# A change to a kernel

A Trainium2 kernel in raw Bass. Each change is traced through the code before it is run; then its result is given, and at the end why.

## The inputs

From the reference program:

~~~python
kernel_name = 'mk_gnn_resnorm_d1_gnn_r8_60a69c'
_drawn_inputs = setup_inputs
def setup_inputs(seed: int=0):
    np.random.seed(seed)
    _w = jnp.asarray
    def _rec_inputs():
        import jax
        import jax.numpy as jnp
        _gk = jax.random.key(seed)
        x = -0.000202 + 1 * jax.random.normal(jax.random.fold_in(_gk, 1), (6250, 128), jnp.float32)
        _s = jax.random.randint(jax.random.fold_in(_gk, 2), (100000,), 0, 6250, jnp.int32)
        _d = jax.random.randint(jax.random.fold_in(_gk, 3), (100000,), 0, 6250, jnp.int32)
        _loop = jnp.arange(6250, dtype=jnp.int32)
        src = jnp.concatenate([_s, _d, _loop])
        dst = jnp.concatenate([_d, _s, _loop])
        _o = jnp.argsort(dst, stable=True)
        src = src[_o]
        dst = dst[_o]
        edge_attr_128 = -8.16379e-05 + 0.999858 * jax.random.normal(jax.random.fold_in(_gk, 12), (206250, 128), jnp.float32)
        return (x, src, dst, edge_attr_128)
    x, src, dst, edge_attr_128 = _rec_inputs()
    def _L0_gnn_setup():
        import jax, jax.numpy as jnp
        import numpy as np
        N_NODES = 6250
        N_EDGES = 100000
        D_FEAT = 128
        N_HEADS = 4
        HEAD_DIM = 32
        def mish(x):
            return x * jnp.tanh(jax.nn.softplus(x))
        key = jax.random.key(seed)
        ks = jax.random.split(key, 12)
        s = 1.0 / np.sqrt(D_FEAT)
        return {'nodes': jax.random.normal(ks[0], (N_NODES, D_FEAT), jnp.float32), 'edges': jax.random.normal(ks[1], (N_EDGES, D_FEAT), jnp.float32), 'Ws_k': jax.random.normal(ks[2], (D_FEAT, N_HEADS, HEAD_DIM), jnp.float32) * s, 'Ws_b': jnp.zeros((N_HEADS, HEAD_DIM), jnp.float32), 'Wr_k': jax.random.normal(ks[3], (D_FEAT, N_HEADS, HEAD_DIM), jnp.float32) * s, 'Wr_b': jnp.zeros((N_HEADS, HEAD_DIM), jnp.float32), 'We_k': jax.random.normal(ks[4], (D_FEAT, N_HEADS, HEAD_DIM), jnp.float32) * s, 'We_b': jnp.zeros((N_HEADS, HEAD_DIM), jnp.float32), 'attn_w': jax.random.normal(ks[5], (HEAD_DIM, 1), jnp.float32) / np.sqrt(HEAD_DIM), 'attn_b': jnp.zeros((1,), jnp.float32), 'senders': jax.random.randint(ks[6], (N_EDGES,), 0, N_NODES, jnp.int32), 'receivers': jax.random.randint(ks[7], (N_EDGES,), 0, N_NODES, jnp.int32)}
    _L0_gnn_all = _L0_gnn_setup()
    _L0_gnn_in = {k: v for k, v in _L0_gnn_all.items() if k in ('Ws_k', 'Ws_b', 'Wr_k', 'Wr_b', 'We_k', 'We_b', 'attn_w', 'attn_b')}
    del _L0_gnn_all
    return {'x': x, 'src': src, 'dst': dst, 'edge_attr_128': edge_attr_128, 'L0_gnn_Ws_k': _L0_gnn_in['Ws_k'], 'L0_gnn_Ws_b': _L0_gnn_in['Ws_b'], 'L0_gnn_Wr_k': _L0_gnn_in['Wr_k'], 'L0_gnn_Wr_b': _L0_gnn_in['Wr_b'], 'L0_gnn_We_k': _L0_gnn_in['We_k'], 'L0_gnn_We_b': _L0_gnn_in['We_b'], 'L0_gnn_attn_w': _L0_gnn_in['attn_w'], 'L0_gnn_attn_b': _L0_gnn_in['attn_b']}
def setup_inputs(seed=0):
    import zlib
    import numpy as np
    out = dict(_drawn_inputs(seed))
    spreads = {'L0_gnn_Ws_b': (0.0, 0.1), 'L0_gnn_Wr_b': (0.0, 0.539), 'L0_gnn_We_b': (0.0, 0.1)}
    factors = {}
    for name, (base, spread) in spreads.items():
        noise = np.random.default_rng([zlib.crc32(name.encode()), seed]).standard_normal(out[name].shape)
        drawn = base * np.exp(spread * noise) if base else spread * noise
        out[name] = jnp.asarray(drawn.astype(out[name].dtype))
    for name, factor in factors.items():
        out[name] = (out[name] * factor).astype(out[name].dtype)
    return out
~~~

## The kernel

This version passes the check below. Parts that the changes do not touch are left out, as marked.

~~~python
from contextlib import ExitStack
import concourse.bass as bass
from concourse import mybir
F32 = mybir.dt.float32
I32 = mybir.dt.int32
BF16 = mybir.dt.bfloat16
ALU = mybir.AluOpType
ACT = mybir.ActivationFunctionType
AX = mybir.AxisListType
P = 128
D = 128
H = 4
HD = D // H
T = 32
CAP = P * T
GT = 4
GROUPS = [(a, GT) for a in range(0, T, GT)]
NG = len(GROUPS)
ZC = D + H
NT = 4
GN = 125
FAR = 2.0 ** 100
TINY = 1e-30
EPS = 1e-5
PREP = 6
AHEAD = 4
SEG_A, SEG_B, SEG_C = 3, 3, 5
ENDS_READ = 2
SEG = SEG_A + SEG_B + SEG_C
FA = 9
FIN_READ = 5
FIN = FA + 1
MSG_NEXT = {4: [0, 1], 5: [2], 6: [3], 7: [4]}
MSG_LAST = {0: [5], 1: [6], 2: [7]}
SUM_NEXT = {5: [0], 6: [1], 7: [2, 3]}
SUM_LAST = {0: [4], 1: [5], 2: [6], 3: [7]}
NCONST = 3
NLATER = 10
VCONST = 12
IOTAS = 11
SEARCH = 3
FLAG = 3
X_LOADS = [(0, 4), (4, 12), (12, 24), (24, 36), (36, 50)]
TABLE_STORES = [(0, 16), (16, 32), (32, 44), (44, 50)]
XR_STORES = [(0, 28), (28, 50)]
ROW_PARTS = [(0, 112), (112, GN)]
LN2 = 0.6931471805599453
ZMAX = 20.0
def gat_kernel(nc, x, src, dst, edges, ws_k, ws_b, wr_k, wr_b, we_k, we_b, attn_w, attn_b, out):
    N = x.shape[0]
    E = edges.shape[0]
    W = -(-E // (CAP - 50))
    S = -(-E // W)
    M = CAP - S
    J = N // GN
    EP = E // GN
    assert N == J * GN and E == GN * EP and W % 2 == 1 and W > 6 and N > 2 * P
    assert X_LOADS[-1][1] == J and TABLE_STORES[-1][1] == J and XR_STORES[-1][1] == J
    BATCHES = [(a, min(GT, J - a)) for a in range(0, J, GT)]
    NB = len(BATCHES)
    ctx = ExitStack()
    with ctx:
        def sb(name, shape, dt=F32):
            return ctx.enter_context(nc.sbuf_tensor(name, shape, dt))
        def sem(name):
            return ctx.enter_context(nc.semaphore(name))
        xs_dram = nc.dram_tensor("xs_table", [N, D], F32).ap()
        xr_dram = nc.dram_tensor("xr_table", [N, D], F32).ap()
        max_dram = nc.dram_tensor("max_table", [N + GN, H], F32).ap()
        acc_dram = nc.dram_tensor("acc_table", [N + GN, ZC], F32).ap()
        z_dram = nc.dram_tensor("z_rows", [E, D], F32).ap()
        logit_dram = nc.dram_tensor("logit_rows", [E, H], F32).ap()
        edge_buf = sb("edge_buf", [P, 2, T, D])
        gath = sb("gath", [P, 2, T, D])
        Z = sb("Z", [P, 2, T * ZC])
        Zv = Z[:, :, :].rearrange("p b (t c) -> p b t c", c=ZC)
        onehot = sb("onehot", [P, 2, T * P])
        OHv = onehot[:, :, :].rearrange("p b (t n) -> p b t n", n=P)
        xT_all = sb("xT_all", [P, J, GN])
        xr_buf = sb("xr_buf", [P, 2, D])
        xr_in = sb("xr_in", [P, 2, D])
        tbuf = sb("tbuf", [P, NT, GT * D])
        edgeT = sb("edgeT", [P, 2, GT, P])
        onehotT = sb("onehotT", [P, 2, GT, P])
        src_i = sb("src_i", [P, 2, T], I32)
        dst_i = sb("dst_i", [P, 2, T], I32)
# ... lines 87 to 115 left out
        own = sb("own", [P, 1])
        ident = sb("ident", [P, P])
        ident_half = sb("ident_half", [P, P], BF16)
        attn_cols = sb("attn_cols", [P, H])
# ... lines 120 to 129 left out
        c_one = sb("c_one", [P, 1])
        c_ln2 = sb("c_ln2", [P, 1])
        c_eps = sb("c_eps", [P, 1])
        ones = sb("ones", [P, 1])
# ... lines 134 to 137 left out
        att = sb("att", [P, D])
        att2 = sb("att2", [P, D])
        rcv = sb("rcv", [P, D])
        y = sb("y", [P, D])
        stats = sb("stats", [P, 6])
        mv = sb("mv", [P, 2])
        lnv = sb("lnv", [P, 1])
        rstd = sb("rstd", [P, 1])
        y_out = sb("y_out", [P, 2, D])
        counts = sb("counts", [GN, 2])
        next_first = sb("next_first", [GN, 1], I32)
        flag_f = sb("flag_f", [1, 1])
        flag_i = sb("flag_i", [1, 1], I32)
        g_small = sb("g_small", [GN, 64])
        g_index = sb("g_index", [GN, 1], I32)
        g_iota = sb("g_iota", [GN, 2], I32)
        g_down_i = sb("g_down_i", [GN, GN], I32)
        flatZ = Z[:, :, :].rearrange("p b f -> p (b f)")
        x_all = flatZ[0:GN, 0:J * D].rearrange("p (j d) -> p j d", d=D)
        xr_stage = x_all
        dst_all = flatZ[0:GN, J * D:J * D + EP].bitcast(I32)
        flatOH = onehot[:, :, :].rearrange("p b f -> p (b f)")
        xs_stage = flatOH[0:GN, 0:J * D].rearrange("p (j d) -> p j d", d=D)
        fall = gath[0:GN, 1, :, :].rearrange("p t d -> p (t d)")[:, 0:EP - 1]
        def ps(name, shape):
            return ctx.enter_context(nc.psum_tensor(name, shape, F32))
        ps_edgeT = ps("ps_edgeT", [P, GT, P])
        ps_onehotT = ps("ps_onehotT", [P, GT, P])
        ps_z = [ps(f"ps_z{i}", [P, GT, D]) for i in range(2)]
        ps_ratio = ps("ps_ratio", [P, GT * D])
        ps_sum = ps("ps_sum", [P, 512])
        ps_dve = ps("ps_dve", [P, 512])
        attn_row = ps_dve[:, 0:D]
        local = ps_dve[:, D:D + 2 * T].rearrange("p (b t) -> p b t", t=T)
        weight = ps_dve[:, D + 2 * T:D + 2 * T + T * H].rearrange("p (t h) -> p t h", h=H)
        ps_ends = ps("ps_ends", [P, 512])
        def halves(ap):
            return ap.bitcast(BF16)[:, 1::2]
        s_const = sem("s_const")
        s_later = sem("s_later")
        s_xall = [sem(f"s_xall{i}") for i in range(len(X_LOADS))]
        s_dall = sem("s_dall")
        s_pool = sem("s_pool")
        s_vconst = sem("s_vconst")
        s_xT_ps = sem("s_xT_ps")
        s_xT = sem("s_xT")
        s_xs_ps = sem("s_xs_ps")
        s_xs = sem("s_xs")
        s_wr = sem("s_wr")
        s_table = sem("s_table")
        s_xrtable = sem("s_xrtable")
        s_base_in = sem("s_base_in")
        s_base = sem("s_base")
        s_base_ps = sem("s_base_ps")
        base_ready = sem("base_ready")
        s_shift = sem("s_shift")
        moved_ps = sem("moved_ps")
        s_search = sem("s_search")
        s_count = sem("s_count")
        s_row = sem("s_row")
        s_flag = sem("s_flag")
        s_sorted_done = sem("s_sorted_done")
        g_init = sem("g_init")
        g_made = sem("g_made")
        g_load = [[sem(f"g_load{c}{k}") for k in range(3)] for c in "ABC"]
# ... lines 203 to 217 left out
        onehot_ready = sem("onehot_ready")
        edgeT_ps = sem("edgeT_ps")
        onehotT_ps = sem("onehotT_ps")
        edgeT_ready = sem("edgeT_ready")
        onehotT_ready = sem("onehotT_ready")
        z_ps = sem("z_ps")
        z_ready = sem("z_ready")
# ... lines 225 to 227 left out
        ln_done = sem("ln_done")
        ratio_ready = sem("ratio_ready")
        mish_ready = sem("mish_ready")
        scored = sem("scored")
        logit_ready = sem("logit_ready")
# ... lines 233 to 245 left out
        past_max, past_w = sem("past_max"), sem("past_w")
        def at(w, g):
            return w * NG + g + 1
        def wait(eng, s, value):
            if not isinstance(value, int) or value > 0:
                eng.wait_ge(s, value)
        def wait_apart(eng, s, value, past):
            eng.wait_ge(s, value)
            eng.sem_inc(past, 1)
        def there(w):
            return not isinstance(w, int) or 0 <= w < W
        def after(w, b, g):
            return (w, b, g + 1) if g + 1 < NG else (w + 1, 1 - b, 0)
        def two_after(w, b, g):
            return after(*after(w, b, g))
        def before(w, b, g):
            return (w, b, g - 1) if g else (w - 1, 1 - b, NG - 1)
        def run(eng, window):
            window(0, 0, 0)
            window(1, 1, 0)
            with eng.Fori(1, W // 2) as i:
                window(i * 2, 0, i)
                window(i * 2 + 1, 1, i)
            window(W - 1, 0, W // 2)
            window(W, 1, W // 2)
            window(W + 1, 0, W // 2 + 1)
        GTILES = E // GN
        g_edge = edge_buf[0:GN, 0, 0, :]
        g_xs = gath[0:GN, 0, 0, :]
        g_xr = gath[0:GN, 0, 1, :]
        g_x = gath[0:GN, 0, 2, :]
        g_acc = gath[0:GN, 0, 3:5, :].rearrange("p t d -> p (t d)")[:, 0:ZC]
        g_new = gath[0:GN, 0, 5:7, :].rearrange("p t d -> p (t d)")[:, 0:ZC]
        g_z = Z[0:GN, 0, 0:D]
        g_msg = Z[0:GN, 0, D:D + ZC]
        g_t = tbuf[0:GN, 0, 0:D]
        g_edgeT = edgeT[:, 0, 0, 0:GN]
        g_same = OHv[0:GN, 0, 0, 0:GN]
        g_bar = OHv[0:GN, 0, 1, 0:GN]
        g_down = OHv[0:GN, 0, 2, 0:GN]
        g_rank = OHv[0:GN, 0, 3, 0:GN]
        g_dst_wide = OHv[0:GN, 0, 4, 0:GN]
        g_logit_wide = OHv[0:GN, 0, 5:9, 0:GN]
        g_barred = OHv[0:GN, 0, 9:13, 0:GN]
        g_fill = OHv[0:GN, 0, 13:17, :].rearrange("p t n -> p (t n)")
        g_src = src_i[0:GN, 0, 0:1]
        g_dst = dst_i[0:GN, 0, 0:1]
        g_den, g_has, g_rden = den[0:GN, :], has[0:GN, :], rden[0:GN, :]
        g_att, g_att2, g_rcv, g_y = att[0:GN, :], att2[0:GN, :], rcv[0:GN, :], y[0:GN, :]
        g_stats, g_mv, g_lnv, g_rstd = stats[0:GN, :], mv[0:GN, :], lnv[0:GN, :], rstd[0:GN, :]
        g_out = y_out[0:GN, 0, :]
        col = lambda a, n: g_small[:, a:a + n]
        g_dstf, g_self, g_trash, g_lead, g_first, g_move, g_moved = [col(c, 1) for c in range(7)]
        g_logit, g_max, g_tmax, g_newmax, g_shift, g_w, g_sum_w = [col(8 + H * c, H) for c in range(7)]
        p_edge = ps_edgeT[:, 0, 0:GN]
        p_z = ps_z[0][0:GN, 0, :]
        p_dst = ps_z[1][0:GN, 0, 0:GN]
        p_logit = ps_onehotT[0:GN, :, 0:GN]
        p_sum = ps_sum[0:GN, 0:ZC]
        KD = [21, 14, 10]
        KA = [5, 1, 2]
        KP = [3, 2, 0]
        def general(eng, path):
            eng.wait_ge(s_flag, FLAG)
            flag = eng.value_load(flag_i[0:1, 0:1], min_val=0, max_val=E)
            with eng.If(flag > 0):
                eng.wait_ge(s_sorted_done, 1)
                path(eng)
        def rows(table, i):
            return table[bass.ds(i * GN, GN), :]
        def general_sp(sp):
            past = lambda s, value: wait_apart(sp, s, value, past_sp)
            sp.wait_ge(g_made, 5)
            for w in range(J + 1):
                sp.dma_start(rows(max_dram, w), g_fill[:, 0:H]).then_inc(g_init, 16)
                sp.dma_start(rows(acc_dram, w), g_fill[:, H:H + ZC]).then_inc(g_init, 16)
            sp.wait_ge(g_init, 16 * (2 * J + 2))
            with sp.Fori(0, GTILES) as i:
                sp.dma_start(g_edge, rows(edges, i)).then_inc(g_load[0][0], 16)
                sp.dma_start(g_src, src[bass.ds(i * GN, GN)].unsqueeze(1)).then_inc(g_load[0][1], 16)
                sp.dma_start(g_dst, dst[bass.ds(i * GN, GN)].unsqueeze(1)).then_inc(g_load[0][2], 16)
# ... lines 327 to 366 left out
        def general_pe(pe):
            unit = ident[0:GN, 0:GN]
            with pe.Fori(0, GTILES) as i:
                pe.wait_ge(g_load[0][0], i * 16 + 16)
                nc.tensor.transpose(p_edge, g_edge, unit).then_inc(g_pe[0], 1)
                pe.wait_ge(g_act[0], i * KA[0] + 1)
                nc.tensor.matmul(p_z, g_edgeT, we_sb[:, :], start=True, stop=True).then_inc(g_pe[0], 1)
                pe.wait_ge(g_dve[0], i * KD[0] + 11)
                nc.tensor.matmul(p_dst, g_dst_wide, unit, start=True, stop=True)
                for h in range(H):
                    last = nc.tensor.matmul(p_logit[:, h, :], g_logit_wide[:, h, :], unit, start=True, stop=True)
                last.then_inc(g_pe[0], 1)
            with pe.Fori(0, GTILES) as i:
                pe.wait_ge(g_dve[1], i * KD[1] + 2)
                nc.tensor.matmul(p_dst, g_dst_wide, unit, start=True, stop=True).then_inc(g_pe[1], 1)
                pe.wait_ge(g_dve[1], i * KD[1] + 13)
                nc.tensor.matmul(p_sum, g_same, g_msg, start=True, stop=True).then_inc(g_pe[1], 1)
        def general_act(act):
            with act.Fori(0, GTILES) as i:
                act.wait_ge(g_pe[0], i * KP[0] + 1)
                nc.scalar.copy(g_edgeT, p_edge).then_inc(g_act[0], 1)
                act.wait_ge(g_dve[0], i * KD[0] + 5)
                for k, (f, bias, scale) in enumerate(((ACT.Exp, 0.0, 1.0), (ACT.Square, c_one[0:GN, 0:1], 1.0),
                                                      (ACT.Ln, c_one[0:GN, 0:1], 1.0),
                                                      (ACT.Exp, c_ln2[0:GN, 0:1], -1.0))):
                    nc.scalar.activation(g_t, g_t, f, bias=bias, scale=scale).then_inc(g_act[0], 1)
                    act.wait_ge(g_act[0], i * KA[0] + 2 + k)
            with act.Fori(0, GTILES) as i:
                act.wait_ge(g_dve[1], i * KD[1] + 12)
                nc.scalar.activation(g_w, g_shift, ACT.Exp).then_inc(g_act[1], 1)
            with act.Fori(0, J) as i:
                act.wait_ge(g_dve[2], i * KD[2] + 9)
                nc.scalar.activation(g_lnv, mv[0:GN, 1:2], ACT.Ln, bias=c_eps[0:GN, 0:1]).then_inc(g_act[2], 1)
                act.wait_ge(g_act[2], i * KA[2] + 1)
                nc.scalar.activation(g_rstd, g_lnv, ACT.Exp, scale=-0.5).then_inc(g_act[2], 1)
        def general_dve(dve):
            V = nc.vector
            def stepper(c, i):
                done = [0]
                def step(instruction):
                    instruction.then_inc(g_dve[c], 1)
                    done[0] += 1
                    if done[0] < KD[c]:
                        wait_apart(dve, g_dve[c], i * KD[c] + done[0], past_dve)
                    return done[0]
                return step
            def widen_receivers(step):
                step(V.tensor_copy(g_dstf, g_dst))
                step(V.tensor_copy(g_dst_wide, g_dstf.to_broadcast([GN, GN])))
            def find_same(step):
                step(V.tensor_scalar(g_same, p_dst, g_dstf, None, ALU.is_equal))
                step(V.tensor_tensor(g_rank, g_same, g_down, ALU.mult))
                step(V.tensor_reduce(g_lead, g_rank, AX.X, ALU.max))
                step(V.tensor_tensor(g_first, g_lead, g_self, ALU.is_equal))
                step(V.tensor_tensor(g_move, g_dstf, g_trash, ALU.subtract))
                step(V.tensor_tensor(g_moved, g_move, g_first, ALU.mult))
                step(V.tensor_tensor(g_index[:, :], g_moved, g_trash, ALU.add))
            heads = lambda ap: ap.rearrange("p (h d) -> p h d", h=H)
            wide = lambda ap: ap.unsqueeze(2).to_broadcast([GN, H, HD])
            V.memset(g_fill[:, 0:H], -FAR).then_inc(g_made, 1)
            V.memset(g_fill[:, H:H + ZC], 0.0).then_inc(g_made, 1)
            dve.wait_ge(g_made, 5)
            V.tensor_copy(g_self, g_iota[:, 0:1]).then_inc(g_made, 1)
# ... lines 430 to 458 left out
            with dve.Fori(0, GTILES) as i:
# ... lines 460 to 465 left out
                for landed in g_gath[1]:
                    dve.wait_ge(landed, i * 16 + 16)
                step(V.tensor_copy(g_newmax, g_max))
                step(V.tensor_copy(g_new, g_acc))
                step(V.tensor_tensor(g_shift, g_logit, g_newmax, ALU.subtract))
                dve.wait_ge(g_act[1], i * KA[1] + 1)
                V.tensor_copy(g_msg[:, D:ZC], g_w).then_inc(past_w, 1)
                wait_apart(dve, past_w, i + 1, past_dve)
                step(V.tensor_tensor(heads(g_msg[:, 0:D]), heads(g_z), wide(g_w), ALU.mult))
                dve.wait_ge(g_pe[1], i * KP[1] + 2)
                step(V.tensor_tensor(g_new, g_new, p_sum, ALU.add))
            with dve.Fori(0, J) as i:
                step = stepper(2, i)
                for landed in g_load[2]:
                    dve.wait_ge(landed, i * 16 + 16)
                step(V.tensor_scalar(g_den, g_acc[:, D:ZC], TINY, None, ALU.max))
                step(V.tensor_scalar(g_has, g_acc[:, D:ZC], 0.0, None, ALU.is_gt))
                step(V.reciprocal(g_rden, g_den))
                step(V.tensor_tensor(heads(g_att), heads(g_acc[:, 0:D]), wide(g_rden), ALU.mult))
                step(V.tensor_tensor(heads(g_rcv), heads(g_xr), wide(g_has), ALU.mult))
                step(V.tensor_tensor(g_att2, g_att, g_rcv, ALU.subtract))
                step(V.tensor_tensor(g_y, g_att2, g_x, ALU.add))
                step(V.bn_stats(g_stats, g_y))
                step(V.bn_aggr(g_mv, g_stats))
                dve.wait_ge(g_act[2], i * KA[2] + 2)
                step(V.tensor_scalar(g_out, g_y, mv[0:GN, 0:1], rstd[0:GN, 0:1], ALU.subtract, ALU.mult))
        xT_ps = [ps_edgeT, ps_onehotT]
        xs_ps = ps_z
        block = ctx.enter_context(nc.Block())
        @block.sync
        def _(sp):
            def load_edges(b, start):
                sp.dma_start(edge_buf[:, b, :, :],
                             edges[bass.ds(start, CAP), :].rearrange("(p t) d -> p t d", t=T))\
                    .then_inc(edge_landed[b], 16)
            def load_senders(b, start):
                sp.dma_start(src_i[:, b, :], src[bass.ds(start, CAP)].rearrange("(p t) -> p t", t=T))\
                    .then_inc(src_landed[b], 16)
            def next_senders(b, rounds, start):
                for g, (_, n) in enumerate(GROUPS):
                    sp.wait_ge(gath_landed[b][g], rounds * (16 * n))
                load_senders(b, start)
            def load_receiver_indices(b, start):
                sp.dma_start(dst_i[:, b, :], dst[bass.ds(start, CAP)].rearrange("(p t) -> p t", t=T))\
                    .then_inc(dst_landed[b], 16)
            def first_row(w):
                return sp.value_load(base_i[0:1, bass.ds(w, 1)], min_val=0, max_val=N - P)
            def load_receivers(b, row):
                sp.dma_start(xr_buf[:, b, :], xr_dram[bass.ds(row, P), :]).then_inc(xr_landed[b], 16)
            def load_own(b, row):
                sp.dma_start(xr_in[:, b, :], xr_dram[bass.ds(row, P), :]).then_inc(own_xr_landed[b], 16)
                sp.dma_start(x_in[:, b, :], x[bass.ds(row, P), :]).then_inc(x_landed[b], 16)
            def store(w, b, row):
                wait_apart(sp, fin, w * FIN + FIN, past_sp)
                wait_apart(sp, stored, w * 16 + 17, past_sp)
                sp.dma_start(out[bass.ds(row, P), :], y_out[:, b, :]).then_inc(stored, 16)
            def load(w, b, start):
                wait_apart(sp, edgeT_ps, at(w - 2, NG - 1), past_sp)
                load_edges(b, start)
                wait_apart(sp, z_ready, at(w - 2, NG - 1), past_sp)
                load_receivers(b, first_row(w))
                wait_apart(sp, prep, (w - 1) * PREP, past_sp)
                load_receiver_indices(b, start)
            def finish(w, b):
                store(w, b, first_row(w))
                load_own(b, first_row(w + 2))
            sp.sem_inc(stored, 17)
            xw = x.rearrange("(p j) d -> p j d", j=J)
            for c, (a, z) in enumerate(X_LOADS):
                for lo, hi in ROW_PARTS:
                    sp.dma_start(x_all[lo:hi, a:z, :], xw[lo:hi, a:z, :]).then_inc(s_xall[c], 16)
            load_edges(0, 0)
            def store_columns(table, stage, a, z, landed):
                tw = table.rearrange("(p j) d -> p j d", j=J)
                for lo, hi in ROW_PARTS:
                    sp.dma_start(tw[lo:hi, a:z, :], stage[lo:hi, a:z, :]).then_inc(landed, 16)
            for a, z in TABLE_STORES:
                sp.wait_ge(s_xs, -(-z // GT))
                store_columns(xs_dram, xs_stage, a, z, s_table)
            by_part = dst.rearrange("(p j) -> p j", j=EP)
# ... lines 546 to 550 left out
            for a, z in XR_STORES:
                sp.wait_ge(s_xs, NB + -(-z // GT))
                store_columns(xr_dram, xr_stage, a, z, s_xrtable)
            sp.wait_ge(s_xrtable, 16 * 2 * len(XR_STORES))
# ... lines 555 to 590 left out
        def _(pool):
            nc.gpsimd.memset(ident[:, :], 0.0).then_inc(s_pool, 1)
            pool.wait_ge(s_pool, 1)
            nc.gpsimd.affine_select(out=ident[:, :], in_=ident[:, :], compare_op=ALU.not_equal, fill=1.0,
                                    base=0, pattern=[[-1, P]], channel_multiplier=1).then_inc(s_pool, 1)
            nc.gpsimd.iota(iota_i[:, :], pattern=[[1, P]], base=0, channel_multiplier=0).then_inc(s_pool, 1)
            nc.gpsimd.iota(iota_pi[:, :], pattern=[[0, 1]], base=0, channel_multiplier=1).then_inc(s_pool, 1)
            def gathers(w, b):
                for g, (a, n) in enumerate(GROUPS):
                    if not isinstance(w, int) or at(w, g) > AHEAD:
                        wait_apart(pool, z_ready, at(w, g) - AHEAD, past_pool)
                    for t in range(a, a + n):
                        nc.gpsimd.indirect_dma_start(
                            gath[:, b, t, :], None, xs_dram,
                            bass.IndirectOffsetOnAxis(ap=src_i[:, b, t:t + 1], axis=0))\
                            .then_inc(gath_landed[b][g], 16)
# ... lines 607 to 618 left out
            general(pool, general_pool)
        @block.tensor
        def _(pe):
            def turn_x(i):
                a, n = BATCHES[i]
                for c, (lo, hi) in enumerate(X_LOADS):
                    if a < hi and lo < a + n:
                        pe.wait_ge(s_xall[c], 32)
                wait(pe, s_xT, i - 1)
                for j in range(n):
                    tr = nc.tensor.transpose(xT_ps[i % 2][:, j, 0:GN], x_all[:, a + j, :], ident[0:GN, 0:GN])
                tr.then_inc(s_xT_ps, 1)
            def times(i, done, weights):
                a, n = BATCHES[i]
                wait(pe, s_xs, done - 1)
                for j in range(n):
                    mm = nc.tensor.matmul(xs_ps[done % 2][0:GN, j, :], xT_all[:, a + j, :], weights[:, :],
                                          start=True, stop=True)
                mm.then_inc(s_xs_ps, 1)
            pe.wait_ge(s_pool, 2)
            turn_x(0)
            pe.wait_ge(s_const, 16 * NCONST)
            for i in range(NB):
                if i + 1 < NB:
                    turn_x(i + 1)
                pe.wait_ge(s_xT, i + 1)
                times(i, i, ws_sb)
            pe.wait_ge(s_wr, 32)
            for i in range(NB):
                times(i, NB + i, wr_sb)
            pe.wait_ge(s_later, 16 * NLATER)
            pe.wait_ge(s_base, 2)
            nc.tensor.matmul(ps_ends[:, 0:W + 2], ones_row[:, :], base_row[:, :], start=True, stop=True)\
                .then_inc(s_base_ps, 1)
            def count_unsorted():
                pe.wait_ge(s_search, SEARCH)
                pe.wait_ge(base_ready, 1)
                nc.tensor.matmul(ps_ends[0:1, 64:66], ones[0:GN, 0:1], counts[:, :], start=True, stop=True)\
                    .then_inc(s_count, 1)
            def turn(w, b, k, g):
                a, n = GROUPS[g]
                if g == 0:
                    pe.wait_ge(edge_landed[b], k * 16 + 16)
                wait(pe, edgeT_ready, at(w, g) - 1)
                for j in range(n):
                    tr = nc.tensor.transpose(ps_edgeT[:, j, :], edge_buf[:, b, a + j, :], ident[:, :])
                tr.then_inc(edgeT_ps, 1)
                pe.wait_ge(onehot_ready, at(w, g))
                wait(pe, onehotT_ready, at(w, g) - 1)
                for j in range(n):
                    tr = nc.tensor.transpose(ps_onehotT[:, j, :].bitcast(BF16)[:, 0:P],
                                             halves(OHv[:, b, a + j, :]), ident_half[:, :])
                tr.then_inc(onehotT_ps, 1)
            def products(w, b, k, g):
                a, n = GROUPS[g]
                q = g % 2
                pe.wait_ge(edgeT_ready, at(w, g))
                pe.wait_ge(onehotT_ready, at(w, g))
                wait(pe, z_ready, at(w, g) - 2)
                if g == 0:
                    pe.wait_ge(xr_landed[b], k * 16 + 16)
                for j in range(n):
                    nc.tensor.matmul(ps_z[q][:, j, :], edgeT[:, q, j, :], we_sb[:, :], start=True, stop=False)
                    mm = nc.tensor.matmul(ps_z[q][:, j, :], onehotT[:, q, j, :], xr_buf[:, b, :],
                                          start=False, stop=True)
                mm.then_inc(z_ps, 1)
            def sums(w, b, g):
                a, n = GROUPS[g]
                if g == 0:
                    wait(pe, fin, (w - 1) * FIN + FIN_READ)
                pe.wait_ge(msg_ready, at(w, g))
                for t in range(a, a + n):
                    mm = nc.tensor.matmul(ps_sum[:, 0:ZC], OHv[:, b, t, :], Zv[:, b, t, :],
                                          start=(t == 0), stop=(t == T - 1))
                mm.then_inc(sum_ready, 1)
            def ends_to_row(w, b):
                pe.wait_ge(seg, w * SEG + SEG_A)
                for c, ends in enumerate((row_max[:, :, 0], row_max[:, :, T - 1],
                                          far_ends[:, b, 0, :], far_ends[:, b, 1, :])):
                    tr = nc.tensor.transpose(ps_ends[0:H, c * P:(c + 1) * P], ends, ident[:, :])
                tr.then_inc(ends_ps, 1)
            def maxima_back(w):
                wait_apart(pe, seg, w * SEG + SEG_A + SEG_B, past_pe)
                im = item_max[:, :].rearrange("h (p k) -> h k p", k=2)
                for c in range(2):
                    tr = nc.tensor.transpose(ps_ends[:, c * H:(c + 1) * H], im[:, c, :], ident[0:H, 0:H])
                tr.then_inc(back_ps, 1)
            def window(w, b, k):
                for g in range(NG):
# ... lines 708 to 727 left out
            pe.wait_ge(s_shift, 4)
            nc.tensor.matmul(ps_z[0][:, 0, :], shift[:, :], y_out[:, (W - 2) % 2, :], start=True, stop=True)\
                .then_inc(moved_ps, 1)
            general(pe, general_pe)
        @block.scalar
        def _(act):
            act.dma_start(ws_sb[:, :], ws_k.rearrange("f h d -> f (h d)")).then_inc(s_const, 16)
            one_row = lambda v: v.rearrange("(o h) d -> o (h d)", o=1).to_broadcast([GN, D])
            for k, bias in enumerate((ws_b, we_b)):
                act.dma_start(bias_in[:, k, :], one_row(bias)).then_inc(s_const, 16)
            nc.scalar.preload_act_table_set("natural_log_exp_and_others")
            act.dma_start(src_i[:, 0, :], src[0:CAP].rearrange("(p t) -> p t", t=T)).then_inc(src_landed[0], 16)
            act.dma_start(dst_i[:, 0, :], dst[0:CAP].rearrange("(p t) -> p t", t=T)).then_inc(dst_landed[0], 16)
            at_window = lambda lo, n: dst[lo:lo + n * S].rearrange("(c s) -> s c", s=S)[0:1, :]
            act.dma_start(base_in[:, 0, 0:W - 1], at_window(0, W - 1), allow_slow_non_contiguous=True)\
                .then_inc(s_base_in, 16)
            act.dma_start(base_in[:, 0, W - 1:W], dst[(W - 1) * S:(W - 1) * S + 1].unsqueeze(0))\
                .then_inc(s_base_in, 16)
            act.dma_start(base_in[:, 1, 1:W - 1], at_window(S - M - 1, W - 2), allow_slow_non_contiguous=True)\
                .then_inc(s_base_in, 16)
            act.dma_start(base_in[:, 1, W - 1:W], dst[E - CAP - 1:E - CAP].unsqueeze(0)).then_inc(s_base_in, 16)
            act.dma_start(wr_sb[:, :], wr_k.rearrange("f h d -> f (h d)")).then_inc(s_wr, 16)
            act.dma_start(bias_r[:, :], one_row(wr_b)).then_inc(s_wr, 16)
            act.dma_start(we_sb[:, :], we_k.rearrange("f h d -> f (h d)")).then_inc(s_later, 16)
            for h in range(H):
                act.dma_start(attn_in[:, h, :], attn_w.rearrange("d o -> o d").to_broadcast([P, HD]))\
                    .then_inc(s_later, 16)
            act.wait_ge(s_vconst, 1)
            for h in range(H):
                act.dma_start(attn_cols[h * HD:(h + 1) * HD, h:h + 1], attn_w).then_inc(s_later, 16)
            act.dma_start(attn_bias[:, :], attn_b.rearrange("(a b) -> a b", a=1).to_broadcast([P, 1]))\
                .then_inc(s_later, 16)
            for i, (a, n) in enumerate(BATCHES):
                act.wait_ge(s_xT_ps, i + 1)
                nc.scalar.copy(xT_all[:, a:a + n, :], xT_ps[i % 2][:, 0:n, 0:GN]).then_inc(s_xT, 1)
            act.wait_ge(s_vconst, VCONST)
            def copy_edgeT(w, b, g):
                n = GROUPS[g][1]
                q = g % 2
                act.wait_ge(edgeT_ps, at(w, g))
                wait(act, z_ps, at(w, g) - 2)
                nc.scalar.copy(edgeT[:, q, 0:n, :], ps_edgeT[:, 0:n, :]).then_inc(edgeT_ready, 1)
            def copy_onehotT(w, b, g):
                n = GROUPS[g][1]
                q = g % 2
                act.wait_ge(onehotT_ps, at(w, g))
                wait(act, z_ps, at(w, g) - 2)
                nc.scalar.copy(onehotT[:, q, 0:n, :], ps_onehotT[:, 0:n, :].bitcast(BF16)[:, :, 0:P])\
                    .then_inc(onehotT_ready, 1)
            def ratio_step(w, g, k):
                tb = tbuf[:, g % NT, 0:GROUPS[g][1] * D]
                if k == 0:
                    act.wait_ge(clamped, at(w, g))
                    nc.scalar.activation(tb, tb, ACT.Exp).then_inc(exp_done, 1)
                elif k == 1:
                    act.wait_ge(exp_done, at(w, g))
                    nc.scalar.activation(tb, tb, ACT.Square, bias=c_one[:, 0:1]).then_inc(sq_done, 1)
                elif k == 2:
                    act.wait_ge(sq_done, at(w, g))
                    nc.scalar.activation(tb, tb, ACT.Ln, bias=c_one[:, 0:1]).then_inc(ln_done, 1)
                else:
                    act.wait_ge(ln_done, at(w, g))
                    wait(act, mish_ready, at(w, g) - 1)
                    nc.scalar.activation(ps_ratio[:, 0:GROUPS[g][1] * D], tb, ACT.Exp, bias=c_ln2[:, 0:1],
                                         scale=-1.0).then_inc(ratio_ready, 1)
            def items(w):
                act.wait_ge(ends_ps, w + 1)
                nc.scalar.copy(item_val[:, :, :].rearrange("h p k -> h k p"),
                               ps_ends[0:H, 0:2 * P].rearrange("h (k p) -> h k p", k=2)).then_inc(items_ready, 1)
                nc.scalar.copy(item_far[:, :, :].rearrange("h p k -> h k p"),
                               ps_ends[0:H, 2 * P:4 * P].rearrange("h (k p) -> h k p", k=2))\
                    .then_inc(items_ready, 1)
            def weights(w, b):
                act.wait_ge(seg, w * SEG + SEG)
                nc.scalar.activation(Zv[:, b, :, D:ZC].rearrange("p t h -> p h t"), shifted[:, :, :], ACT.Exp)\
                    .then_inc(w_ready, 1)
            def inverse_std(w):
                act.wait_ge(fin, w * FIN + FA)
                nc.scalar.activation(lnv[:, :], mv[:, 1:2], ACT.Ln, bias=c_eps[:, 0:1]).then_inc(rstd_step, 1)
                act.wait_ge(rstd_step, w * 2 + 1)
                nc.scalar.activation(rstd[:, :], lnv[:, :], ACT.Exp, scale=-0.5).then_inc(rstd_step, 1)
            def window(w, b, k):
                for g in range(NG):
                    w1, b1, g1 = two_after(w, b, g)
                    here, coming = there(w), there(w1) and there(w)
                    if coming:
                        copy_edgeT(w1, b1, g1)
                        copy_onehotT(w1, b1, g1)
                    if here:
                        ratio_step(w, g, 0)
                        ratio_step(w, g, 1)
# ... lines 819 to 834 left out
        def _(dve):
            nc.vector.memset(attn_cols[:, :], 0.0).then_inc(s_vconst, 1)
            nc.vector.memset(c_one[:, :], 1.0).then_inc(s_vconst, 1)
            nc.vector.memset(c_ln2[:, :], LN2).then_inc(s_vconst, 1)
            nc.vector.memset(c_eps[:, :], EPS).then_inc(s_vconst, 1)
            nc.vector.memset(ones[:, :], 1.0).then_inc(s_vconst, 1)
# ... lines 841 to 845 left out
            nc.vector.tensor_copy(iota_p[:, :], iota_pi[:, :]).then_inc(s_vconst, 1)
            nc.vector.tensor_copy(ident_half[:, :], ident[:, :]).then_inc(s_vconst, 1)
            def row_steps(part):
                if part == 0:
# ... lines 850 to 878 left out
            for done in range(2 * NB):
                a, n = BATCHES[done % NB]
                stage, bias = (xs_stage, bias_s) if done < NB else (xr_stage, bias_r)
                if done == NB:
                    dve.wait_ge(s_wr, 32)
                dve.wait_ge(s_xs_ps, done + 1)
                nc.vector.tensor_tensor(stage[:, a:a + n, :], xs_ps[done % 2][0:GN, 0:n, :],
                                        bias[:, :].unsqueeze(1).to_broadcast([GN, n, D]), ALU.add)\
                    .then_inc(s_xs, 1)
                if done == 0:
# ... lines 889 to 898 left out
            def look_for_unsorted():
                dve.wait_ge(s_dall, 48)
                nc.vector.tensor_tensor(fall, dst_all[:, 1:EP], dst_all[:, 0:EP - 1], ALU.is_lt).then_inc(s_search, 1)
                nc.vector.tensor_tensor(counts[:, 1:2], next_first[:, :], dst_all[:, EP - 1:EP], ALU.is_lt)\
                    .then_inc(s_search, 1)
                dve.wait_ge(s_search, 1)
                nc.vector.tensor_reduce(counts[:, 0:1], fall, AX.X, ALU.add).then_inc(s_search, 1)
            def raise_flag():
                dve.wait_ge(s_count, 1)
                nc.vector.tensor_copy(bad[:, 3 * W:3 * W + 2], ps_ends[0:1, 64:66]).then_inc(s_flag, 1)
                dve.wait_ge(s_flag, 1)
                nc.vector.tensor_reduce(flag_f[:, :], bad[:, :], AX.X, ALU.add).then_inc(s_flag, 1)
                dve.wait_ge(s_flag, 2)
                nc.vector.tensor_copy(flag_i[:, :], flag_f[:, :]).then_inc(s_flag, 1)
            def last_rows():
                delta, start = base_f[:, W:W + 1], base_f[:, W + 1:W + 2]
                nc.vector.tensor_scalar(iota_d[:, :], iota_f[:, :], iota_p[:, 0:1], None, ALU.subtract)\
                    .then_inc(s_shift, 1)
                nc.vector.tensor_scalar(early[:, :], iota_f[:, :], start, None, ALU.is_lt).then_inc(s_shift, 1)
                nc.vector.tensor_scalar(own[:, :], iota_p[:, :], start, None, ALU.is_ge).then_inc(s_shift, 1)
                dve.wait_ge(s_shift, 2)
                nc.vector.scalar_tensor_tensor(out=shift[:, :], in0=iota_d[:, :], scalar=delta, in1=early[:, :],
                                               op0=ALU.is_equal, op1=ALU.mult).then_inc(s_shift, 1)
# ... lines 922 to 939 left out
                                          far[:, b, 0:T:T - 1].unsqueeze(2).to_broadcast([P, 2, H])).then_inc(prep, 1)
            def one_hots(w, b, g):
                a, n = GROUPS[g]
                wait(dve, sum_ready, at(w - 2, g))
                dve.wait_ge(prep, w * PREP + 1)
                nc.vector.tensor_tensor(OHv[:, b, a:a + n, :],
                                        iota_f[:, :].unsqueeze(1).to_broadcast([P, n, P]),
                                        local[:, b, a:a + n].unsqueeze(2).to_broadcast([P, n, P]),
                                        ALU.is_equal).then_inc(onehot_ready, 1)
            def add_gathered(w, b, k, g):
                a, n = GROUPS[g]
                dve.wait_ge(z_ps, at(w, g))
                if g == 0 and not there(w - 1):
                    dve.wait_ge(s_xrtable, 16 * 2 * len(XR_STORES))
                dve.wait_ge(gath_landed[b][g], k * (16 * n) + 16 * n)
                nc.vector.tensor_tensor(Zv[:, b, a:a + n, 0:D], ps_z[g % 2][:, 0:n, :],
                                        gath[:, b, a:a + n, :], ALU.add).then_inc(z_ready, 1)
            def clamp(w, b, g):
                a, n = GROUPS[g]
                dve.wait_ge(z_ready, at(w, g))
                tb = tbuf[:, g % NT, 0:n * D].rearrange("p (t d) -> p t d", d=D)
                nc.vector.tensor_scalar(tb, Zv[:, b, a:a + n, 0:D], ZMAX, None, ALU.min).then_inc(clamped, 1)
            def mish(w, b, g):
                a, n = GROUPS[g]
                dve.wait_ge(ratio_ready, at(w, g))
                tb = tbuf[:, g % NT, 0:n * D].rearrange("p (t d) -> p t d", d=D)
                ratio = ps_ratio[:, 0:n * D].rearrange("p (t d) -> p t d", d=D)
                nc.vector.scalar_tensor_tensor(out=tb, in0=ratio, scalar=1.0, in1=Zv[:, b, a:a + n, 0:D],
                                               op0=ALU.subtract, op1=ALU.mult, reverse0=True)\
                    .then_inc(mish_ready, 1)
            def score(w, b, g):
                n = GROUPS[g][1]
                dve.wait_ge(mish_ready, at(w, g))
                tb = tbuf[:, g % NT, 0:n * D].rearrange("p (t d) -> p t d", d=D)
                row = attn_row.unsqueeze(1)
                nc.vector.tensor_tensor(tb, tb, row.to_broadcast([P, n, D]), ALU.mult).then_inc(scored, 1)
            def reduce_heads(w, b, g):
                a, n = GROUPS[g]
                dve.wait_ge(scored, at(w, g))
                tb = tbuf[:, g % NT, 0:n * D].rearrange("p (t h d) -> p t h d", h=H, d=HD)
                nc.vector.tensor_reduce(logit[:, b, :, a:a + n].rearrange("p h t -> p t h"), tb, AX.X, ALU.add)\
                    .then_inc(logit_ready, 1)
            def maxima_in_partitions(w, b):
                base = w * SEG
                lg = logit[:, b, :, :].rearrange("p h t -> p (h t)")
                run_ = run_max[:, :, :].rearrange("p h t -> p (h t)")
                row_ = row_max[:, :, :].rearrange("p h t -> p (h t)")
                dve.wait_ge(logit_ready, at(w, NG - 1))
                nc.vector.tensor_scalar(lg, lg, attn_bias[:, 0:1], None, ALU.add).then_inc(seg, 1)
                dve.wait_ge(seg, base + 1)
                nc.vector.tensor_tensor_scan(run_, pen[:, b, 0:H * T], lg, 0.0, ALU.add, ALU.max).then_inc(seg, 1)
                dve.wait_ge(seg, base + 2)
                nc.vector.tensor_tensor_scan(row_[:, ::-1], pen[:, b, 1:H * T + 1][:, ::-1], run_[:, ::-1], 0.0,
                                             ALU.add, ALU.max).then_inc(seg, 1)
# ... lines 994 to 1027 left out
            def weights_near(w, b):
                dve.wait_ge(w_ready, w + 1)
                nc.vector.tensor_copy(weight, Zv[:, b, :, D:ZC]).then_inc(w_near, 1)
            def messages(w, b, g):
                a, n = GROUPS[g]
                dve.wait_ge(w_near, w + 1)
                zz = Zv[:, b, a:a + n, 0:D].rearrange("p t (h d) -> p t h d", h=H)
                ww = weight[:, a:a + n, :].unsqueeze(3).to_broadcast([P, n, H, HD])
                nc.vector.tensor_tensor(zz, zz, ww, ALU.mult).then_inc(msg_ready, 1)
            def attended(w, b, k, part):
# ... lines 1038 to 1040 left out
                if part == 0:
                    dve.wait_ge(sum_ready, at(w, NG - 1))
                    nc.vector.tensor_scalar(den[:, :], ps_sum[:, D:ZC], TINY, None, ALU.max).then_inc(fin, 1)
                    nc.vector.tensor_scalar(has[:, :], ps_sum[:, D:ZC], 0.0, None, ALU.is_gt).then_inc(fin, 1)
                elif part == 1:
                    dve.wait_ge(fin, base + 2)
# ... lines 1047 to 1050 left out
                elif part == 2:
                    dve.wait_ge(fin, base + 4)
                    nc.vector.tensor_tensor(heads(att[:, :]), heads(ps_sum[:, 0:D]), wide(rden[:, :]), ALU.mult)\
                        .then_inc(fin, 1)
            def moments(w, b, k, part):
# ... lines 1056 to 1069 left out
            def normalise(w, b, k):
                dve.wait_ge(rstd_step, w * 2 + 2)
                if there(w - 2) and there(w + 1):
                    dve.wait_ge(stored, w * 16 + 1)
                if not there(w + 1):
                    last_normalise(b)
                    return
                nc.vector.tensor_scalar(y_out[:, b, :], y[:, :], mv[:, 0:1], rstd[:, 0:1], ALU.subtract, ALU.mult)\
                    .then_inc(fin, 1)
            def last_normalise(b):
                dve.wait_ge(stored, (W - 1) * 16 + 1)
                nc.vector.tensor_scalar(att[:, :], y[:, :], mv[:, 0:1], rstd[:, 0:1], ALU.subtract, ALU.mult)\
                    .then_inc(moved_ps, 1)
                dve.wait_ge(moved_ps, 2)
                nc.vector.scalar_tensor_tensor(out=y_out[:, b, :], in0=att[:, :], scalar=own[:, 0:1],
                                               in1=ps_z[0][:, 0, :], op0=ALU.mult, op1=ALU.add).then_inc(fin, 1)
            def aside(w, b, k, g, part):
                if g == 3 and there(w - 1):
                    subtract_maxima(w - 1, 1 - b, part)
                if g == 4 and there(w - 2):
                    attended(w - 2, b, k - 1, part)
                if g == 5 and there(w - 2):
                    moments(w - 2, b, k - 1, part)
                if (g, part) in ((4, 3), (6, 2)) and there(w + 1) and there(w):
                    prepare(w + 1, 1 - b, k + b if b else k, 1 if g == 4 else 2)
            def all_messages(w, b, g):
                for m in MSG_NEXT.get(g, []) if there(w - 1) else []:
                    messages(w - 1, 1 - b, m)
                for m in MSG_LAST.get(g, []) if there(w - 2) else []:
                    messages(w - 2, b, m)
# ... lines 1100 to 1141 left out
_INS = ["x", "src", "dst", "edge_attr_128", "L0_gnn_Ws_k", "L0_gnn_Ws_b", "L0_gnn_Wr_k", "L0_gnn_Wr_b",
        "L0_gnn_We_k", "L0_gnn_We_b", "L0_gnn_attn_w", "L0_gnn_attn_b"]
def kernel(**inputs):
# ... lines 1145 to 1150 left out
    for name in _INS:
        a = _np.ascontiguousarray(inputs[name])
        arrays[f"in_{name}_dram"] = a
        args.append(nc.dram_tensor(f"in_{name}_dram", a.shape, _mybir.dt.from_np(a.dtype), kind="ExternalInput").ap())
    shape = tuple(inputs["x"].shape)
    args.append(nc.dram_tensor("out_0_dram", shape, _mybir.dt.float32, kind="ExternalOutput").ap())
    gat_kernel(nc, *args)
    r = _run(nc, [arrays], core_ids=[0])
    return r.results[0]["out_0_dram"]
~~~

## The check

Each version is built for the chip and then run in the instruction-level simulator with its race detector on. The run must end, and the outputs must be finite and agree with the reference within bounds. A version can fail by a data race, a semaphore race, a deadlock, NaN or inf, wrong values, a read of memory that it has not written, or a refusal by the build. The simulator fills memory that was never written with NaN and refuses most reads of bytes that still belong to an earlier tile.

## Change 1, to the kernel above

~~~diff
--- before.py
+++ after.py
@@ -161,18 +161,21 @@
         fall = gath[0:GN, 1, :, :].rearrange("p t d -> p (t d)")[:, 0:EP - 1]
         def ps(name, shape):
             return ctx.enter_context(nc.psum_tensor(name, shape, F32))
-        ps_edgeT = ps("ps_edgeT", [P, GT, P])
+        ps_edgeT = [ps(f"ps_edgeT{i}", [P, GT, P]) for i in range(2)]
         ps_onehotT = ps("ps_onehotT", [P, GT, P])
         ps_z = [ps(f"ps_z{i}", [P, GT, D]) for i in range(2)]
         ps_ratio = ps("ps_ratio", [P, GT * D])
         ps_sum = ps("ps_sum", [P, 512])
-        ps_dve = ps("ps_dve", [P, 512])
+        ps_dve = ps_sum[:, ZC:512]
         attn_row = ps_dve[:, 0:D]
         local = ps_dve[:, D:D + 2 * T].rearrange("p (b t) -> p b t", t=T)
         weight = ps_dve[:, D + 2 * T:D + 2 * T + T * H].rearrange("p (t h) -> p t h", h=H)
         ps_ends = ps("ps_ends", [P, 512])
         def halves(ap):
             return ap.bitcast(BF16)[:, 1::2]
+        def turned_half(lo, hi, g):
+            q = g % 2
+            return ps_onehotT[:, lo:hi, :].bitcast(BF16)[:, :, q * P:(q + 1) * P]
         s_const = sem("s_const")
         s_later = sem("s_later")
         s_xall = [sem(f"s_xall{i}") for i in range(len(X_LOADS))]
@@ -297,7 +300,7 @@
         col = lambda a, n: g_small[:, a:a + n]
         g_dstf, g_self, g_trash, g_lead, g_first, g_move, g_moved = [col(c, 1) for c in range(7)]
         g_logit, g_max, g_tmax, g_newmax, g_shift, g_w, g_sum_w = [col(8 + H * c, H) for c in range(7)]
-        p_edge = ps_edgeT[:, 0, 0:GN]
+        p_edge = ps_edgeT[0][:, 0, 0:GN]
         p_z = ps_z[0][0:GN, 0, :]
         p_dst = ps_z[1][0:GN, 0, 0:GN]
         p_logit = ps_onehotT[0:GN, :, 0:GN]
@@ -489,7 +492,7 @@
                 step(V.bn_aggr(g_mv, g_stats))
                 dve.wait_ge(g_act[2], i * KA[2] + 2)
                 step(V.tensor_scalar(g_out, g_y, mv[0:GN, 0:1], rstd[0:GN, 0:1], ALU.subtract, ALU.mult))
-        xT_ps = [ps_edgeT, ps_onehotT]
+        xT_ps = [ps_edgeT[0], ps_onehotT]
         xs_ps = ps_z
         block = ctx.enter_context(nc.Block())
         @block.sync
@@ -659,14 +662,14 @@
                 a, n = GROUPS[g]
                 if g == 0:
                     pe.wait_ge(edge_landed[b], k * 16 + 16)
-                wait(pe, edgeT_ready, at(w, g) - 1)
+                wait(pe, edgeT_ready, at(w, g) - 2)
                 for j in range(n):
-                    tr = nc.tensor.transpose(ps_edgeT[:, j, :], edge_buf[:, b, a + j, :], ident[:, :])
+                    tr = nc.tensor.transpose(ps_edgeT[g % 2][:, j, :], edge_buf[:, b, a + j, :], ident[:, :])
                 tr.then_inc(edgeT_ps, 1)
                 pe.wait_ge(onehot_ready, at(w, g))
-                wait(pe, onehotT_ready, at(w, g) - 1)
+                wait(pe, onehotT_ready, at(w, g) - 2)
                 for j in range(n):
-                    tr = nc.tensor.transpose(ps_onehotT[:, j, :].bitcast(BF16)[:, 0:P],
+                    tr = nc.tensor.transpose(turned_half(j, j + 1, g)[:, 0, :],
                                              halves(OHv[:, b, a + j, :]), ident_half[:, :])
                 tr.then_inc(onehotT_ps, 1)
             def products(w, b, k, g):
@@ -766,14 +769,13 @@
                 q = g % 2
                 act.wait_ge(edgeT_ps, at(w, g))
                 wait(act, z_ps, at(w, g) - 2)
-                nc.scalar.copy(edgeT[:, q, 0:n, :], ps_edgeT[:, 0:n, :]).then_inc(edgeT_ready, 1)
+                nc.scalar.copy(edgeT[:, q, 0:n, :], ps_edgeT[q][:, 0:n, :]).then_inc(edgeT_ready, 1)
             def copy_onehotT(w, b, g):
                 n = GROUPS[g][1]
                 q = g % 2
                 act.wait_ge(onehotT_ps, at(w, g))
                 wait(act, z_ps, at(w, g) - 2)
-                nc.scalar.copy(onehotT[:, q, 0:n, :], ps_onehotT[:, 0:n, :].bitcast(BF16)[:, :, 0:P])\
-                    .then_inc(onehotT_ready, 1)
+                nc.scalar.copy(onehotT[:, q, 0:n, :], turned_half(0, n, g)).then_inc(onehotT_ready, 1)
             def ratio_step(w, g, k):
                 tb = tbuf[:, g % NT, 0:GROUPS[g][1] * D]
                 if k == 0:
~~~

### Trace

1. The diff in order.
- `ps_edgeT` becomes a list of two [128,4,128] fp32 PSUM tensors.
- `ps_dve` is no longer a tensor. It becomes the AP `ps_sum[:, ZC:512]`, so `attn_row`, `local` and `weight` move into the bank of `ps_sum`.
- `turned_half(lo, hi, g)` is new and selects bf16 columns `q*P:(q+1)*P` of each fp32 row of `ps_onehotT`.
- `p_edge` and `xT_ps[0]` now name `ps_edgeT[0]`.
- In `turn`, the waits on `edgeT_ready` and `onehotT_ready` go from `at(w, g) - 1` to `at(w, g) - 2`, and the targets alternate with `g % 2`.
- `copy_edgeT` reads `ps_edgeT[q]`, and `copy_onehotT` reads `turned_half(0, n, g)`.

2. PSUM space. Each [128,4,128] or [128,512] fp32 tensor is 2048 bytes, which is one bank. Before the change there were edgeT, onehotT, z0, z1, ratio, sum, dve and ends: 8 banks. After it there are edgeT0, edgeT1, onehotT, z0, z1, ratio, sum and ends: again 8. The space fits exactly.

3. Does the `ps_dve` view fit? ZC = 132, so the view holds 380 columns. `attn_row` takes 0:128, `local` 128:192 and `weight` 192:320. In the bank these are columns 132:260, 260:324 and 324:452. `sums` writes 0:132. The byte ranges are disjoint, and column 132 starts at byte 528, which is 4-byte aligned. `local` and `weight` rearrange as before. The write of `local` is in the left-out part of `prepare`, and the write of `attn_row` is not printed either; neither is guessed at.

4. Does `start=(t == 0)` in `sums` harm the vector data sharing that bank? The Trainium skill says that a first matmul clears the written bits over the whole 2 KiB bank on the quadrants it touches, but not the data, and that VectorE can read bytes whose bit is clear. The matmul writes only columns 0:132. The values of `attn_row`, `local` and `weight` therefore survive the clear.

5. Slots of `ps_edgeT`. NG = 8 is even, so the parity of g matches the parity of at(w,g)-1 in every window: at(0,0)=1 uses slot 0, at(0,1)=2 slot 1, at(0,7)=8 slot 1, at(1,0)=9 slot 0.
- For at = 3 (slot 0), PE waits for `edgeT_ready` >= 1, which is the copy of at = 1 out of slot 0.
- For at = 9 it waits for 7, the copy of g = 6, slot 0. For the last window (W = 51: 206250/4046 rounds up to 51), at(50,7) = 408 waits for 406, slot 1.
- The two slots are different banks, so ACT reading slot 0 while PE writes slot 1 touches no common bank. This half is sound. At at = 1 and 2 the helper omits the wait. PE's earlier use of slot 0, for x, is drained by ACT's `s_xT` copies, and `times` waits for `s_xT` up to NB before the windows.

6. Waits outside the copies. The SP `load` waits for `edgeT_ps` at(w-2, NG-1), a count of PE completions that still goes up once per group. The SBUF halves `edgeT[:, q]` and `onehotT[:, q]` are still guarded by `z_ps` at -2. No semaphore gains a second producer.

7. `turned_half` bytes. `ps_onehotT[:, lo:hi, :].bitcast(BF16)` is [128, n, 256]. q = 0 takes bytes 0:256 of each 512-byte row, and q = 1 takes bytes 256:512. PE writes 128 bf16 values in a unit step from an aligned start, so each pair fills one word. The copy reads [128, 4, 128], the same shape as before. The values go where they are expected.

8. Can PE write one half of `ps_onehotT` while ACT reads the other? All four rows of both halves lie in one 2 KiB bank. Take at = 2: PE needs `onehot_ready` >= 2 and no `onehotT_ready` at all (2 - 2 = 0). ACT's copy of at = 1 waits only for `onehotT_ps` >= 1. For at = 3, PE needs `onehotT_ready` >= 1, while the copy of at = 2 may be running. The old wait of at - 1 held PE until the previous copy had finished. Another wait might restore this order: `edgeT_ready` at(w,g)-2 concerns an older group, and `onehot_ready` comes from VectorE, which `one_hots` raises after waiting for `sum_ready` of w-2 and `prep`, neither of them tied to the previous ACT copy. In the left-out part of PE's `window`, `products` could stand between two turns. Its waits for at(w,g) would cover the copy if it were products of the immediately preceding group. ACT works two groups ahead in `window` (`two_after`), so that interleaving cannot be read with certainty. This collision is likely, but it rests partly on unseen lines.

9. The shared `ps_sum` bank in a middle trip. At g = 4 VectorE runs `messages(w-1, 1-b, 0)` and `messages(w-1, 1-b, 1)` from MSG_NEXT.
- Message 0 ends with `.then_inc(msg_ready, 1)`.
- PE's `sums` waits for `msg_ready` at(w-1, 0), plus `fin` for g = 0, and then writes `ps_sum[:, 0:ZC]` with four matmuls.
- Message 1 waits only for `w_near` >= w, which is already met, and reads `weight` in columns 324:452 of the same bank.
Is there a wait on `sum_ready` between them? `messages` has none. So the PE write and the VectorE read of one bank, on the same quadrants, are unordered.

10. The other VectorE readers. `score` reads `attn_row` after waiting for `mish_ready` only, and `one_hots` reads `local` after waiting for `sum_ready` at(w-2, g) and `prep`. At g = 5, 6 and 7 further sums of window w-1 are due while `score` of the current window runs. `weights_near` writes `weight` after `w_ready` alone, while no printed wait there names the previous sums. `attended` reads `ps_sum` after the last `sum_ready`, which was already ordered. The printed helpers thus leave the bank open in many places. Before the change `ps_dve` was a bank of its own, and its printed users are all VectorE instructions.

11. Does disjointness of columns excuse this? The Trainium skill says that TensorE writes and VectorE accesses in one bank and quadrant at the same time collide even at disjoint columns. The hardware raises an error and does not arbitrate. The operands cover all 128 partitions, so all four quadrants are shared.

12. Weighing. Space, slot parity, shapes and byte ranges hold, and no new wait can form a cycle, because the changed waits only became weaker. The `ps_sum` bank conflict follows from printed lines alone and recurs in every window. The `ps_onehotT` halves add a second, probable one. The forecast is an unordered PSUM bank access between engines, reported as a data race. The remaining doubt is whether the checker counts bank conflicts at disjoint bytes.

Verdict before the run: it fails with a data race (chance of passing: 15 in 100).

### Result

The version failed with a data race.

~~~text
PsumBankConflict: PSUM bank conflict (core 0): PE WRITE(ps_onehotT) and the earlier Activation READ(ps_onehotT) both use PSUM bank 2, partitions 0-31, and nothing orders them: the earlier instruction is Activation instruction #36 and engine PE is only synchronized with Activation instructions through #34.
Prior Instruction I-3222 : ACT TensorCopy wait:S[onehotT_ps]>=1 out=[dt.float32@onehotT_set:[[1024, 128], [1, 512]]] in=[dt.bfloat16@ps_onehotT_set:[[1024, 128], [256, 4], [1, 128]]]  update:S[onehotT_ready]++1
Current Instruction I-1860 :  PE Matmult wait:S[onehot_ready]>=2 out=[dt.bfloat16@ps_onehotT_set+128:[[1024, 128], [1, 128]]] in=[dt.bfloat16@ident_half_set:[[128, 128], [1, 128]], dt.bfloat16@onehot_set+1025:[[16384, 128], [2, 128]]] start_tensor_calc=True stop_tensor_calc=True is_transpose=True tile_size=(128, 128) tile_position=(0, 0) 
~~~

## Trying a fix

Step 8 found it: PE's transpose at `onehot_ready` >= 2 writes bank 2 beside Activation #36, whose `ps_onehotT` read follows `onehotT_ps` >= 1; PE is synchronized only through #34. The lowered `onehotT_ready` wait must return. Steps 9 to 11's `ps_sum` sharing needs separate storage; SBUF spares banks.

~~~diff
--- before.py
+++ after.py
@@ -167,5 +167,5 @@
         ps_ratio = ps("ps_ratio", [P, GT * D])
         ps_sum = ps("ps_sum", [P, 512])
-        ps_dve = ps_sum[:, ZC:512]
+        ps_dve = sb("near_dve", [P, D + 2 * T + T * H])
         attn_row = ps_dve[:, 0:D]
         local = ps_dve[:, D:D + 2 * T].rearrange("p (b t) -> p b t", t=T)
@@ -668,5 +668,5 @@
                 tr.then_inc(edgeT_ps, 1)
                 pe.wait_ge(onehot_ready, at(w, g))
-                wait(pe, onehotT_ready, at(w, g) - 2)
+                wait(pe, onehotT_ready, at(w, g) - 1)
                 for j in range(n):
                     tr = nc.tensor.transpose(turned_half(j, j + 1, g)[:, 0, :],
~~~

PE now writes either half of `ps_onehotT` only after the previous copy, while `ps_edgeT` keeps two banks. The vector operands leave `ps_sum`, and PSUM stays at 8 banks. SBUF gains 320 fp32 columns, 1280 bytes per partition. The printed large buffers leave room for that, although some allocations are left out. The unprinted writers of `attn_row` and `local` are likely VectorE, which can write SBUF. The restored wait passed before, so no cycle is expected. Chance of passing: 85 in 100.

The patched version passed the check.

The run confirms that the patched version passes (it was not run on a chip). The `- 1` wait cures the reported fault. It gives up the overlap of one-hot transposes with the previous copy, so the alternation in `turned_half` is no longer needed; the two `ps_edgeT` banks stay. No run tested the `ps_dve` move alone, so the `ps_sum` conflict is not proven; SBUF room and unprinted writers were guessed.

## Why change 1 failed

The deciding rule is in the message and in the Trainium skill: bank and 32-partition quadrant count, not the address. Before the change, `at(w, g) - 1` held PE until the previous copy had finished.

A chip would be harmed if the two accesses overlap in time: the Trainium skill reports a collision error and wrong reads for a TensorE write against a ScalarE read, even at disjoint columns.

The trace in hindsight. Step 8 decided it, with the exact pair (at = 2 against the copy of at = 1), but called it only "likely" and tied it to unseen lines. The message settles that no left-out wait orders the pair.

Step 12 put the `ps_sum` bank first and this one as "a second, probable one"; the reported fault is the `ps_onehotT` pair. The `ps_sum` conflict of steps 9 to 11 is likely, but no run reported it, and PE's `window`, which places `sums`, is partly left out. Step 12 is therefore false in "follows from printed lines alone", and the "unordered" of step 9 is not shown: `SUM_NEXT` puts the first sums at g = 5, messages 0 and 1 are at g = 4, and in a middle trip the `fin` wait in `sums` orders that pair, since VectorE raises that count in `attended` after both messages. The patched version lacks that sharing, since `ps_dve` is in SBUF.

Step 5 is false in "`times` waits for `s_xT`": `times` waits for `s_xs`, and the loop around it waits with `pe.wait_ge(s_xT, i + 1)`. The conclusion there stands.

The bank counts (8 and 8), W = 51 and 408 recount correctly.

To carry over. When a PSUM buffer is double-buffered and its wait is loosened by one, check that the two slots differ in bank or in 32-partition quadrant. Slots that share both still need an order between the accesses of two different engines, reads included, whatever columns they use.
